# A change to a kernel

A Trainium2 kernel in raw Bass. Each change is traced through the code before it is run; then its result is given, and at the end why.

## The inputs

From the reference program:

~~~python
kernel_name = 'mk_adaln_d1_jaxref_r8_e43f67'
~~~

The reference program's inputs, by name, type and shape:

~~~text
L0_attn_x: float32 [2, 1024, 128]
L0_attn_W_q: float32 [128, 128]
L0_attn_b_q: float32 [128]
L0_attn_W_k: float32 [128, 128]
L0_attn_b_k: float32 [128]
L0_attn_W_v: float32 [128, 128]
L0_attn_b_v: float32 [128]
L0_attn_W_o: float32 [128, 128]
L0_attn_b_o: float32 [128]
L0_ffn_gate_w: float32 [16, 128]
L0_ffn_Wg: float32 [16, 256, 128]
L0_ffn_Wu: float32 [16, 256, 128]
L0_ffn_Wd: float32 [16, 128, 256]
L0_ffn_Ws_g: float32 [256, 128]
L0_ffn_Ws_u: float32 [256, 128]
L0_ffn_Ws_d: float32 [128, 256]
L0_c: float32 [2, 128]
L0_wmod: float32 [128, 768]
~~~

## The kernel

This version passes the check below. Parts that the changes do not touch are left out, as marked.

~~~python
from contextlib import ExitStack
import concourse.bass as bass
from concourse import mybir
P = 128
B, N, D = 2, 1024, 128
H = 16
E, F = 16, 256
CAP = 2 * N // E
FT = F // P
TILES = B * N // P
TPB = N // P
GT = 4
GROUPS = TILES // GT
GPB = GROUPS // B
GN = GT * P
HALF = N // 2
QUARTERS = HALF // P
ROUNDS = CAP // 8
ROWS = 2 * B * E
UNITS = 2 * B
WCOLS = 3 * FT * P
PAIRS = E // 2
PRODUCTS = PAIRS // 2 + 1
WSLOTS = 4
XSLOTS = 2 * UNITS
AHEAD = 6
LN_EPS = 1e-5
# ... lines 28 to 30 left out
ALU = mybir.AluOpType
ACT = mybir.ActivationFunctionType
AX_X = mybir.AxisListType.X
EARLY = {"c": (0, B), "bq": (B, B + 1), "eps": (B + 1, B + 2), "wmod": (B + 2, B + 2 + 6 * D)}
ATTN = {"wq": (0, 128), "wk": (128, 256), "wv": (256, 384), "wo": (384, 512), "bv": (512, 640),
        "bo": (640, 768), "gate": (768, 784)}
CONST = {"ident": (0, 128), "flip": (128, 256), "blocks": (256, 384), "heads": (384, 400),
         "dec": (400, 408), "epsdec": (408, 416)}
MOD_SA, MOD_CA, MOD_GA, MOD_SB, MOD_CB, MOD_GB = range(6)
def adaln_moe_block(nc, x, early, attn, bk_row, const, iota, wexp, out):
    xhat_rows = [nc.dram_tensor(f"xhat_rows{b}", [N, D], F32, kind="Internal").ap() for b in range(B)]
    base_rows = [nc.dram_tensor(f"base_rows{b}", [N, D], F32, kind="Internal").ap() for b in range(B)]
# ... lines 43 to 45 left out
    with ctx:
        def sb(name, shape, dt=F32):
            return ctx.enter_context(nc.sbuf_tensor(name, shape, dt))
        def sem(name):
            return ctx.enter_context(nc.semaphore(name))
        x_sb = sb("x_sb", [P, TILES, D])
        xg = sb("xg", [P, TILES, D])
        early_sb = sb("early_sb", [P, EARLY["wmod"][1]])
        attn_sb = sb("attn_sb", [P, ATTN["gate"][1]])
# ... lines 55 to 61 left out
        ones = sb("ones", [P, GN])
# ... lines 63 to 76 left out
        ga_diag = sb("ga_diag", [P, B, P])
        gb_diag = sb("gb_diag", [P, B, P])
        gb_row = sb("gb_row", [P, B, D])
        wo_gated = sb("wo_gated", [P, B, D])
        bo_gated = sb("bo_gated", [P, B, D])
# ... lines 82 to 89 left out
        qT = sb("qT", [P, TILES, P])
# ... lines 91 to 94 left out
        kv_heads = sb("kv_heads", [P, B, D + H])
        den = sb("den", [P, 2, GT, H])
        rden = sb("rden", [P, 2, GT, H])
        att = sb("att", [P, 2, GT, D])
        attT = sb("attT", [P, 2, GT, P])
        top = sb("top", [P, TILES])
        shifted = sb("shifted", [P, TILES, E])
# ... lines 102 to 131 left out
        y_sb = sb("y_sb", [P, TILES, D])
        def col(t, table, name):
            a, b = table[name]
            return t[:, a:b]
        def group(t, g):
            return t[:, g * GT:(g + 1) * GT, :]
        def tiled(p, width=P):
            return p.rearrange("p (t q) -> p t q", q=width)
        ident, flip = col(const_sb, CONST, "ident"), col(const_sb, CONST, "flip")
        blocks, heads = col(const_sb, CONST, "blocks"), col(const_sb, CONST, "heads")
        dec, epsdec = col(const_sb, CONST, "dec"), col(const_sb, CONST, "epsdec")
        eps_col = col(early_sb, EARLY, "eps")
        wmod_at = EARLY["wmod"][0]
        def modulation(j, b):
            return mod[:, j * B + b:j * B + b + 1]
        def gate_col(which, b):
            return gates[:, which, b:b + 1]
        psum = ctx.enter_context(nc.psum_tensor("psum", [P, 8 * GN], F32))
        def banks(i, n=1):
            return psum[:, i * GN:(i + n) * GN]
        q_ps, k_ps, v_ps = banks(0), banks(1), banks(2)
        kv_ps = (banks(3), banks(0))
        t_ps = (banks(4), banks(5))
        attT_ps = banks(5)
        route_ps = (banks(4), banks(6), banks(7), banks(4))
        o_ps = (banks(6, 2), banks(1, 2))
        y_ps = (banks(3), banks(0))
        mod_ps, ga_ps, warm_ps = banks(6), banks(7), banks(3)
        gb_ps, scoresT_ps = banks(5), banks(4)
        def norm_ps(n):
            return t_ps[n % 2] if n < GROUPS else route_ps[n - GROUPS]
        acc = (banks(0), banks(3), banks(5), banks(4))
        room = (banks(1), banks(2), banks(6), banks(7))
        hid_ps = room
        merge_ps = room[3]
        gu_ps, xeT_ps, eo_ps = room[0:2], room[2], room[3]
        x_in = [sem(f"x_in{g}") for g in range(GROUPS)]
        early_in, attn_in, const_in, bk_in = sem("early_in"), sem("attn_in"), sem("const_in"), sem("bk_in")
        bk_steps = sem("bk_steps")
        iota_in, shared_in = sem("iota_in"), sem("shared_in")
        w_in = [sem(f"w_in{n}") for n in range(WSLOTS)]
        rows_out, base_out = sem("rows_out"), sem("base_out")
        rows_in = [sem(f"rows_in{n}") for n in range(XSLOTS)]
        scattered = [sem(f"scattered{b}") for b in range(B)]
        base_in = [sem(f"base_in{g}") for g in range(GROUPS)]
        y_out = sem("y_out")
        ones_set = sem("ones_set")
        exp_c_done, silu_steps = sem("exp_c_done"), sem("silu_steps")
        mod_mm, ga_mm, mod_steps, gate_steps = sem("mod_mm"), sem("ga_mm"), sem("mod_steps"), sem("gate_steps")
        gadiag_done, gated_done = sem("gadiag_done"), sem("gated_done")
        gbdiag_done, gb_mm, gbrow_done = sem("gbdiag_done"), sem("gb_mm"), sem("gbrow_done")
        xg_done = sem("xg_done")
# ... lines 184 to 186 left out
        xhat_dve, xhat_pool = sem("xhat_dve"), sem("xhat_pool")
        xT_mm, hT_done = sem("xT_mm"), sem("hT_done")
        q_mm, k_mm, v_mm, kv_mm = sem("q_mm"), sem("k_mm"), sem("v_mm"), sem("kv_mm")
        q_done, k_done, v_done = sem("q_done"), sem("k_done"), sem("v_done")
        ksum_done, kvfull_done, kv_done = sem("ksum_done"), sem("kvfull_done"), sem("kv_done")
        o_mm, den_done, rden_done, att_done = sem("o_mm"), sem("den_done"), sem("rden_done"), sem("att_done")
        attT_mm, attT_done = sem("attT_mm"), sem("attT_done")
        y_mm, x1_done = sem("y_mm"), sem("x1_done")
        logit_mm = sem("logit_mm")
        top_done, shift_done, expd_done = sem("top_done"), sem("shift_done"), sem("expd_done")
# ... lines 197 to 208 left out
        MOD_COPIED, MOD_SCALES = 1, 3
        LISTED, MERGED = 1, 8
        BE = B * E
        def halves_b(g):
            return (xhat_act, (g + 1) * GT // 2) if g < GROUPS - 1 else (xhat_dve, (GROUPS + 1) * GT // 2)
        def number(p):
            k, odd = p
            return k * 2 + odd
        def before(p):
            k, odd = p
            return (k, 0) if odd else (k - 1, 1)
        def after(p):
            k, odd = p
            return (k + 1, 0) if odd else (k, 1)
        def x_slot(p, u):
            return p[1] * UNITS + u
        def w_slot(p, u):
            return p[1] * 2 + u // B
        FIRST, LAST = (0, 0), (PAIRS // 2 - 1, 1)
        def same(p, q):
            return isinstance(p[0], int) and p == q
        def by_product(p, u):
            return u >= B and (p[1] == 1 or same(p, FIRST))
        def products_before(p):
            return 0 if same(p, FIRST) else p[0] + 1
        def scatters_before(p, u):
            k, odd = p
            return u // B if same(p, FIRST) else k * 3 + odd * 2 + u // B - 1
        def all_steps(engine, step):
            for u in range(UNITS):
                step(FIRST, u)
            for u in range(UNITS - 1):
                step(after(FIRST), u)
            with engine.Fori(0, PAIRS // 2 - 1) as k:
                step((k, 1), UNITS - 1)
                for u in range(UNITS):
                    step((k + 1, 0), u)
                for u in range(UNITS - 1):
                    step((k + 1, 1), u)
            step(LAST, UNITS - 1)
        block = ctx.enter_context(nc.Block())
        @block.sync
        def _(sp):
            sp.dma_start(group(x_sb, 0), group(x_v, 0)).then_inc(x_in[0], 16)
            sp.dma_start(early_sb[:, :], early).then_inc(early_in, 16)
            sp.dma_start(bk_sb[:, :], bk_row).then_inc(bk_in, 16)
            sp.dma_start(group(x_sb, 1), group(x_v, 1)).then_inc(x_in[1], 16)
            sp.dma_start(const_sb[:, :], const).then_inc(const_in, 16)
            sp.dma_start(attn_sb[:, :], attn).then_inc(attn_in, 16)
            for g in range(2, GROUPS):
                sp.dma_start(group(x_sb, g), group(x_v, g)).then_inc(x_in[g], 16)
            sp.dma_start(wshared[:, :], wexp[E, :, :]).then_inc(shared_in, 16)
            sp.dma_start(iota_sb[:, :], iota).then_inc(iota_in, 16)
            for n in range(WSLOTS):
                sp.dma_start(wring[:, n, :], wexp[n, :, :]).then_inc(w_in[n], 16)
            for g in range(GROUPS):
                rows = slice((g % GPB) * GN, (g % GPB + 1) * GN)
                sp.wait_ge(x1_done, g + 1)
                sp.dma_start(base_rows[g // GPB][rows, :].rearrange("(t p) d -> p t d", p=P), group(xg, g)).then_inc(base_out, 16)
                sp.wait_ge(*halves_b(g))
                sp.wait_ge(xhat_pool, (GROUPS + g + 1) * GT // 2)
                sp.dma_start(xhat_rows[g // GPB][rows, :].rearrange("(t p) d -> p t d", p=P), group(xhat, g)).then_inc(rows_out, 16)
            with sp.Fori(1, PAIRS // 2) as k:
                for n in range(WSLOTS):
                    sp.wait_ge(eo_mm, (k - 1) * 2 * UNITS + B * (n + 1))
                    sp.dma_start(wring[:, n, :], wexp[bass.ds(k * WSLOTS + n, 1), :, :].rearrange("a p n -> p (a n)")).then_inc(w_in[n], 16)
            for g in range(GROUPS):
                if g % GPB == 0:
                    sp.wait_ge(scattered[g // GPB], 16 * (E - PRODUCTS))
                rows = slice((g % GPB) * GN, (g % GPB + 1) * GN)
                sp.dma_start(group(base_sb, g), base_rows[g // GPB][rows, :].rearrange("(t p) d -> p t d", p=P)).then_inc(base_in[g], 16)
            for g in range(GROUPS):
                sp.wait_ge(y_done, g + 1)
                sp.dma_start(group(out_v, g), group(y_sb, g)).then_inc(y_out, 16)
            sp.wait_ge(y_out, 16 * GROUPS)
        @block.gpsimd
        def _(pool):
            def normalise(n, src):
                g = n % GROUPS
                pool.wait_ge(minus_mean_done, n + 1)
                pool.wait_ge(rstd_done, n + 1)
                if n >= GROUPS:
                    pool.wait_ge(xT_mm, g + 1)
                for t in range(GT // 2):
                    m = n * GT + t
                    pool.tensor_scalar(xhat[:, g * GT + t, :], src[:, g * GT + t, :], minus_mean[:, m:m + 1], rstd[:, m:m + 1],
                                       op0=ALU.add, op1=ALU.mult).then_inc(xhat_pool, 1)
            normalise(0, x_sb)
            pool.wait_ge(bk_in, 16)
            pool.tensor_scalar(bk_high[:, :], bk_sb[:, 0:D], 1.0, 0.0, op0=ALU.mult, op1=ALU.add).then_inc(bk_steps, 1)
            pool.tensor_scalar(bk_self[:, :], bk_sb[:, 0:D], bk_sb[:, D + 1:D + 2], 0.0, op0=ALU.mult, op1=ALU.add).then_inc(bk_steps, 1)
            pool.wait_ge(bk_steps, 1)
            pool.tensor_scalar(bk_rest[:, :], bk_high[:, :].bitcast(F32), bk_sb[:, D:D + 1], 0.0, op0=ALU.mult, op1=ALU.add)\
                .then_inc(bk_steps, 1)
            pool.wait_ge(bk_steps, 3)
            pool.tensor_tensor(bk_parts[:, :], bk_self[:, :], bk_rest[:, :], op=ALU.add).then_inc(bk_steps, 1)
            for n in range(1, GROUPS):
                normalise(n, x_sb)
            pool.wait_ge(gated_done, 2)
            for g in range(GROUPS):
                pool.tensor_tensor(group(xg, g), group(x_sb, g),
                                   bo_gated[:, g // GPB:g // GPB + 1, :].to_broadcast([P, GT, D]),
                                   op=ALU.add).then_inc(xg_done, 1)
            pool.wait_ge(gate_steps, 4)
            for b in range(B):
                pool.tensor_scalar(gb_diag[:, b, :], ident, gate_col(1, b), 0.0, op0=ALU.mult, op1=ALU.add).then_inc(gbdiag_done, 1)
            for n in range(GROUPS, 2 * GROUPS):
                normalise(n, xg)
            for c in range(GROUPS):
                for f in range(FT):
# ... lines 319 to 323 left out
                    pool.tensor_tensor(hid_s[:, c % 2, f, :], gelu_s[:, c % 2, f, :], up_s[:, c % 2, f, :],
                                       op=ALU.mult).then_inc(shid_done, 1)
            def expert_batch(n):
                return n // B, n % B
            def gather(n):
                e, b = expert_batch(n)
                if n >= XSLOTS:
                    pool.wait_ge(xeT_mm, n - XSLOTS + 1)
                pool.indirect_dma_start(
                    out=xe[:, n % XSLOTS, :], out_offset=None, in_=xhat_rows[b],
                    in_offset=bass.IndirectOffsetOnAxis(ap=chosen_row[:, e, b:b + 1], axis=0)).then_inc(rows_in[n % XSLOTS], 16)
            def scatter(p, u):
                e, b = number(p) * 2 + u // B, u % B
                if scatters_before(p, u):
                    pool.wait_ge(scattered[b], 16 * scatters_before(p, u))
                pool.wait_ge(weighed_done, scatters_before(p, u) * B + b + 1)
                pool.indirect_dma_start(
                    out=base_rows[b], out_offset=bass.IndirectOffsetOnAxis(ap=chosen_row[:, e, b:b + 1], axis=0),
                    in_=weighed[:, u // B, b, :], in_offset=None, compute_op=ALU.add).then_inc(scattered[b], 16)
            pool.wait_ge(rows_out, 16 * GROUPS)
            pool.wait_ge(base_out, 16 * GROUPS)
# ... lines 345 to 353 left out
        def _(act):
            act.wait_ge(early_in, 16)
            act.activation(exp_c[:, :], col(early_sb, EARLY, "c"), ACT.Exp, scale=-1.0).then_inc(exp_c_done, 1)
            def norm_std(n):
                act.wait_ge(moments_done, (n + 1) * GT)
                act.activation(std[:, n * GT:(n + 1) * GT], moments[:, n * GT:(n + 1) * GT, 1], ACT.Sqrt,
                               bias=eps_col).then_inc(std_done, 1)
            def normalise_b(g):
                n = GROUPS + g
                act.wait_ge(shift_b_done, g + 1)
                act.wait_ge(xT_mm, g + 1)
                for t in range(GT // 2, GT):
                    m = n * GT + t
                    act.activation(xhat[:, g * GT + t, :], xg[:, g * GT + t, :], ACT.Identity, scale=rstd[:, m:m + 1],
                                   bias=shift_b[:, g * GT + t:g * GT + t + 1]).then_inc(xhat_act, 1)
            def modulated(n, scale, shift):
                g = n % GROUPS
                act.wait_ge(xT_mm, n + 1)
                act.activation(group(hT, g), tiled(norm_ps(n)), ACT.Identity, scale=scale[:, g // GPB:g // GPB + 1],
                               bias=modulation(shift, g // GPB)).then_inc(hT_done, 1)
            def modulated_a(g):
                if g == 0:
                    act.wait_ge(mod_steps, MOD_SCALES)
                modulated(g, scale_a, MOD_SA)
            def query(g):
                act.wait_ge(q_mm, g + 1)
                act.activation(group(qT, g), tiled(q_ps), ACT.Relu, bias=col(early_sb, EARLY, "bq")).then_inc(q_done, 1)
            def key(g):
                act.wait_ge(k_mm, g + 1)
                if g >= 2:
                    act.wait_ge(kv_mm, g - 1)
                act.activation(k_sb[:, g % 2, :, :], tiled(k_ps), ACT.Relu).then_inc(k_done, 1)
            norm_std(0)
            norm_std(1)
            modulated_a(0)
            norm_std(2)
            modulated_a(1)
            norm_std(3)
            for g in range(GROUPS):
                query(g)
                key(g)
                if g + 2 < GROUPS:
                    modulated_a(g + 2)
            def attention_out(g):
                act.wait_ge(attT_mm, g + 1)
                if g >= 2:
                    act.wait_ge(y_mm, g - 1)
                act.activation(attT[:, g % 2, :, :], tiled(attT_ps), ACT.Copy).then_inc(attT_done, 1)
            def modulated_b(g):
                modulated(GROUPS + g, scale_b, MOD_SB)
            attention_out(0)
            attention_out(1)
            norm_std(GROUPS)
            attention_out(2)
            normalise_b(0)
            modulated_b(0)
            norm_std(GROUPS + 1)
            normalise_b(1)
            attention_out(3)
            modulated_b(1)
            norm_std(GROUPS + 2)
            normalise_b(2)
            norm_std(GROUPS + 3)
            modulated_b(2)
            modulated_b(GROUPS - 1)
            for b in range(B):
                act.wait_ge(shift_done, (b + 1) * GPB)
                at = slice(b * TPB, (b + 1) * TPB)
                act.activation(expd[:, at, :], shifted[:, at, :], ACT.Exp).then_inc(expd_done, 1)
            act.wait_ge(gb_mm, 1)
            act.activation(gb_row[:, :, :], tiled(gb_ps[:, 0:B * D]), ACT.Copy).then_inc(gbrow_done, 1)
            for c in range(GROUPS):
                for f in range(FT):
                    n = c * FT + f + 1
                    act.wait_ge(sg_mm, n)
                    if c >= 2:
                        act.wait_ge(shid_done, n - 2 * FT)
                    act.activation(gelu_s[:, c % 2, f, :], hid_ps[f], ACT.Gelu).then_inc(sgelu_done, 1)
                    act.wait_ge(su_mm, n)
                    act.activation(up_s[:, c % 2, f, :], hid_ps[FT + f], ACT.Copy).then_inc(sup_done, 1)
            def evacuate_x(p, u):
                b = u % B
                act.wait_ge(xeT_mm, number(p) * UNITS + u + 1)
                act.activation(xeT[:, u, :], xeT_ps[:, u * P:(u + 1) * P], ACT.Identity,
                               scale=scale_b[:, b:b + 1], bias=modulation(MOD_SB, b)).then_inc(xeT_done, 1)
            def gelu(p, u):
                act.wait_ge(gu_mm, number(p) * UNITS + u + 1)
                act.activation(gelu_e[:, u, :, :], tiled(gu_ps[u % 2][:, 0:F]), ACT.Gelu).then_inc(gelu_done, 1)
            def high_part(p, u):
                b = u % B
                act.wait_ge(eo_mm, number(p) * UNITS + u + 1)
                if not same(p, FIRST):
                    act.wait_ge(back_mm, (products_before(p) - 1) * B + b + 1)
                act.activation(eo_hi[:, b, :], eo_ps[:, 0:D], ACT.Copy,
                               scale=chosen_w[:, bass.ds(number(p) * 2 + 1, 1), b]).then_inc(hi_done, 1)
                act.activation(eo_full[:, b, :], eo_ps[:, 0:D], ACT.Copy,
                               scale=chosen_w[:, bass.ds(number(p) * 2 + 1, 1), b]).then_inc(hi_done, 1)
            def step(p, u):
                if u + 1 < UNITS:
                    evacuate_x(p, u + 1)
                elif not same(p, LAST):
                    evacuate_x(after(p), 0)
                gelu(p, u)
                if u == UNITS - 1:
                    if by_product(p, u - 1):
                        high_part(p, u - 1)
                elif u == 0 and not same(p, FIRST) and by_product(before(p), UNITS - 1):
                    high_part(before(p), UNITS - 1)
            def gate_moe(g):
                act.wait_ge(back_mm, B * (PRODUCTS - 1) + g // GPB + 1)
                act.activation(moeT[:, g, :], acc[g], ACT.Copy, scale=gate_col(1, g // GPB)).then_inc(moe_act, 1)
            act.wait_ge(merge_steps, MERGED)
            evacuate_x(FIRST, 0)
# ... lines 467 to 471 left out
        def _(dve):
            dve.memset(ones[:, :], 1.0).then_inc(ones_set, 1)
            dve.wait_ge(ones_set, 1)
            dve.tensor_copy(ones_two[:, :], ones[0:2, 0:P]).then_inc(ones_set, 1)
            def norm_stats(n, src):
                g = n % GROUPS
                for t in range(GT):
                    dve.bn_stats(stats[:, n * GT + t, :], src[:, g * GT + t, :]).then_inc(stats_done, 1)
                for t in range(GT):
                    dve.wait_ge(stats_done, n * GT + t + 1)
                    dve.bn_aggr(moments[:, n * GT + t, :], stats[:, n * GT + t, :]).then_inc(moments_done, 1)
            def norm_factors(n):
                at = slice(n * GT, (n + 1) * GT)
                dve.wait_ge(moments_done, (n + 1) * GT)
                dve.tensor_scalar_mul(minus_mean[:, at], moments[:, at, 0], -1.0).then_inc(minus_mean_done, 1)
                dve.wait_ge(std_done, n + 1)
                dve.reciprocal(rstd[:, at], std[:, at]).then_inc(rstd_done, 1)
                dve.wait_ge(rstd_done, n + 1)
            def normalise(n, src):
                g = n % GROUPS
                norm_factors(n)
                if n >= GROUPS:
                    dve.wait_ge(xT_mm, g + 1)
                for t in range(GT // 2, GT):
                    m = n * GT + t
                    dve.tensor_scalar(xhat[:, g * GT + t, :], src[:, g * GT + t, :], minus_mean[:, m:m + 1], rstd[:, m:m + 1],
                                      op0=ALU.add, op1=ALU.mult).then_inc(xhat_dve, 1)
            def norm_factors_b(g):
                at = slice((GROUPS + g) * GT, (GROUPS + g + 1) * GT)
                norm_factors(GROUPS + g)
                dve.tensor_tensor(shift_b[:, g * GT:(g + 1) * GT], minus_mean[:, at], rstd[:, at], op=ALU.mult)\
                    .then_inc(shift_b_done, 1)
            dve.wait_ge(x_in[0], 16)
# ... lines 505 to 509 left out
            dve.wait_ge(silu_steps, 2)
            dve.tensor_tensor(silu_c[:, :], col(early_sb, EARLY, "c"), sig_c[:, :], op=ALU.mult).then_inc(silu_steps, 1)
            normalise(0, x_sb)
            dve.wait_ge(x_in[1], 16)
# ... lines 514 to 526 left out
            raw = mod[:, :].rearrange("p (j b) -> p j b", b=B)[:, MOD_GA:MOD_GB + 1:MOD_GB - MOD_GA, :]
            dve.tensor_scalar(gate_sign[:, :, :], raw, 0.0, 2.0, op0=ALU.is_ge, op1=ALU.mult).then_inc(gate_steps, 1)
            dve.tensor_scalar(gate_turned[:, :, :], raw, -1.0, 0.25, op0=ALU.mult, op1=ALU.max).then_inc(gate_steps, 1)
            dve.wait_ge(gate_steps, 2)
            dve.scalar_tensor_tensor(gate_size[:, :, :], raw, 0.25, gate_turned[:, :, :], op0=ALU.max, op1=ALU.max)\
                .then_inc(gate_steps, 1)
            dve.wait_ge(gate_steps, 3)
            dve.scalar_tensor_tensor(gates[:, :, :], gate_sign[:, :, :], -1.0, gate_size[:, :, :], op0=ALU.add, op1=ALU.mult)\
                .then_inc(gate_steps, 1)
            dve.wait_ge(gate_steps, 4)
            dve.wait_ge(const_in, 16)
            for b in range(B):
                dve.tensor_scalar_mul(ga_diag[:, b, :], ident, gate_col(0, b)).then_inc(gadiag_done, 1)
            def heads_of(b):
                dve.wait_ge(kv_mm, (b + 1) * GPB)
                dve.tensor_copy(ksum[:, b:b + 1], kv_ps[b][:, D:D + 1]).then_inc(ksum_done, 1)
                dve.wait_ge(ksum_done, b + 1)
                dve.scalar_tensor_tensor(kv_full[:, b, :], col(attn_sb, ATTN, "bv"), ksum[:, b:b + 1],
                                         kv_ps[b][:, 0:D], op0=ALU.mult, op1=ALU.add).then_inc(kvfull_done, 1)
                dve.tensor_scalar_mul(kv_heads[:, b, D:D + H], heads, ksum[:, b:b + 1]).then_inc(kv_done, 1)
                dve.wait_ge(kvfull_done, b + 1)
                dve.tensor_tensor(kv_heads[:, b, 0:D], kv_full[:, b, :], blocks, op=ALU.mult).then_inc(kv_done, 1)
            for g in range(GROUPS):
                if g >= 2:
                    dve.wait_ge(kv_mm, g - 1)
                dec_g = dec[:, (g % GPB) * GT:(g % GPB + 1) * GT].unsqueeze(2)
                dve.tensor_copy(v_sb[:, g % 2, :, D:D + 1], dec_g).then_inc(v_done, 1)
                dve.wait_ge(v_mm, g + 1)
                dve.tensor_tensor(v_sb[:, g % 2, :, 0:D], tiled(v_ps), dec_g.to_broadcast([P, GT, D]),
                                  op=ALU.mult).then_inc(v_done, 1)
                if g == 1:
                    dve.wait_ge(ga_mm, 1)
                    dve.wait_ge(attn_in, 16)
                    for name, gated in (("wo", wo_gated), ("bo", bo_gated)):
                        dve.tensor_tensor(gated[:, :, :], tiled(ga_ps[:, 0:B * D]),
                                          col(attn_sb, ATTN, name).unsqueeze(1).to_broadcast([P, B, D]),
                                          op=ALU.mult).then_inc(gated_done, 1)
                if g == GPB:
                    heads_of(0)
            def divide(g):
                s = g % 2
                dve.wait_ge(o_mm, g + 1)
                if g >= 2:
                    dve.wait_ge(attT_mm, g - 1)
                eps_g = epsdec[:, (g % GPB) * GT:(g % GPB + 1) * GT]
                o = tiled(o_ps[s], 256)
                dve.tensor_tensor(den[:, s, :, :], o[:, :, D:D + H], eps_g.unsqueeze(2).to_broadcast([P, GT, H]),
                                  op=ALU.add).then_inc(den_done, 1)
                dve.wait_ge(den_done, g + 1)
                dve.reciprocal(rden[:, s, :, :], den[:, s, :, :]).then_inc(rden_done, 1)
                dve.wait_ge(rden_done, g + 1)
                dve.tensor_tensor(att[:, s, :, :].rearrange("p t (h k) -> p t h k", h=H),
                                  o[:, :, 0:D].rearrange("p t (h k) -> p t h k", h=H),
                                  rden[:, s, :, :].unsqueeze(3).to_broadcast([P, GT, H, D // H]),
                                  op=ALU.mult).then_inc(att_done, 1)
            def residual(g):
                dve.wait_ge(y_mm, g + 1)
                dve.wait_ge(xg_done, g + 1)
                dve.tensor_tensor(group(xg, g), group(xg, g), tiled(y_ps[g % 2]), op=ALU.add).then_inc(x1_done, 1)
                dve.wait_ge(x1_done, g + 1)
            def soften_in(g):
                at = slice(g * GT, (g + 1) * GT)
                logits = tiled(route_ps[g][:, 0:GT * E], E)
                dve.wait_ge(logit_mm, g + 1)
                dve.tensor_reduce(top[:, at], logits, axis=AX_X, op=ALU.max).then_inc(top_done, 1)
                dve.wait_ge(top_done, g + 1)
                dve.tensor_tensor(shifted[:, at, :], logits, top[:, at].unsqueeze(2).to_broadcast([P, GT, E]),
                                  op=ALU.subtract).then_inc(shift_done, 1)
            def soften_out():
                for b in range(B):
                    at = slice(b * TPB, (b + 1) * TPB)
                    dve.wait_ge(expd_done, b + 1)
                    dve.tensor_reduce(total[:, at], expd[:, at, :], axis=AX_X, op=ALU.add).then_inc(total_done, 1)
                dve.wait_ge(total_done, B)
                dve.reciprocal(rtotal[:, :], total[:, :]).then_inc(rtotal_done, 1)
                dve.wait_ge(rtotal_done, 1)
                for b in range(B):
                    at = slice(b * TPB, (b + 1) * TPB)
                    dve.tensor_tensor(scores[:, :, :, b, :], expd[:, at, :].rearrange("p (h q) e -> p q h e", h=2),
                                      rtotal[:, at].rearrange("p (h q) -> p q h", h=2).unsqueeze(3).to_broadcast([P, QUARTERS, 2, E]),
                                      op=ALU.mult).then_inc(score_done, 1)
            divide(0)
            divide(1)
            heads_of(1)
            residual(0)
            norm_stats(GROUPS, xg)
            divide(2)
            norm_factors_b(0)
            residual(1)
            norm_stats(GROUPS + 1, xg)
            divide(3)
            norm_factors_b(1)
            residual(2)
            norm_stats(GROUPS + 2, xg)
            soften_in(0)
            norm_factors_b(2)
            residual(3)
            norm_stats(GROUPS + 3, xg)
            normalise(GROUPS + 3, xg)
            soften_in(1)
            soften_in(2)
            soften_in(3)
            soften_out()
            dve.wait_ge(scoresT_mm, 1)
            for r in range(ROUNDS):
                at = slice(8 * r, 8 * r + 8)
                now, then = work[:, r % 2, :] if r else scoresT_ps[0:ROWS, :], work[:, (r + 1) % 2, :]
                if r:
                    dve.wait_ge(strike_done, r)
                dve.max(best[:, at], now).then_inc(max_done, 1)
                dve.wait_ge(max_done, r + 1)
                if r < ROUNDS - 1:
                    if r:
# ... lines 640 to 649 left out
            def by_batch(a):
                return a.rearrange("p (b e) -> p b e", b=B)
# ... lines 652 to 657 left out
            dve.wait_ge(merge_steps, LISTED + 3)
            dve.tensor_tensor(place_add[:, :], place_gap[:, :], first_wins[:, :], op=ALU.mult).then_inc(merge_steps, 1)
            dve.wait_ge(merge_steps, LISTED + 5)
            for chosen in (chosen_row, chosen_at):
                dve.tensor_tensor(chosen[:, :, :].rearrange("p e b -> p b e"), by_batch(second_place[:, :]),
                                  by_batch(place_add[:, :]), op=ALU.add).then_inc(merge_steps, 1)
            def way_back(p, b):
                if not same(p, FIRST):
                    dve.wait_ge(back_mm, (products_before(p) - 1) * B + b + 1)
                dve.tensor_scalar(back[:, b, :], iota_sb[:, :], chosen_at[:, bass.ds(number(p) * 2 + 1, 1), b], None,
                                  op0=ALU.is_equal).then_inc(back_done, 1)
            def hidden(p, u):
                dve.wait_ge(gelu_done, number(p) * UNITS + u + 1)
                dve.tensor_tensor(hid_e[:, u, :, :], gelu_e[:, u, :, :], tiled(gu_ps[u % 2][:, F:2 * F]),
                                  op=ALU.mult).then_inc(hid_done, 1)
            def take_out(p, u):
                b = u % B
# ... lines 675 to 679 left out
                else:
# ... lines 681 to 684 left out
                    dve.scalar_tensor_tensor(weighed[:, u // B, b, :], eo_ps[:, 0:D], w, gb_row[:, b, :],
                                             op0=ALU.mult, op1=ALU.mult).then_inc(weighed_done, 1)
            def step(p, u):
                hidden(p, u)
                if u:
                    take_out(p, u - 1)
                elif not same(p, FIRST):
                    take_out(before(p), UNITS - 1)
                if by_product(p, u):
                    way_back(p, u % B)
# ... lines 695 to 701 left out
            def finish(g):
                dve.wait_ge(base_in[g], 16)
                dve.wait_ge(moeT_mm, g + 1)
                dve.tensor_tensor(group(y_sb, g), group(base_sb, g), tiled(room[g]), op=ALU.add).then_inc(y_done, 1)
            for g in range(GROUPS):
                finish(g)
        @block.tensor
        def _(pe):
            pe.wait_ge(ones_set, 1)
            for _ in range(WARM):
                pe.matmul(warm_ps, ones[:, 0:P], ones[:, :], start=True, stop=True)
            pe.wait_ge(silu_steps, 3)
            pe.wait_ge(early_in, 16)
            for j in range(6):
                last = pe.matmul(mod_ps[:, j * B:(j + 1) * B], early_sb[:, wmod_at + j * D:wmod_at + (j + 1) * D],
                                 silu_c[:, :], start=True, stop=True)
            last.then_inc(mod_mm, 1)
            def transposes(n):
                g = n % GROUPS
                pe.wait_ge(xhat_pool, (n + 1) * GT // 2)
                for t in range(GT):
                    if t == GT // 2:
                        if n < GROUPS:
                            pe.wait_ge(xhat_dve, (n + 1) * GT // 2)
                        else:
                            pe.wait_ge(*halves_b(g))
                    last = pe.transpose(norm_ps(n)[:, t * P:(t + 1) * P], xhat[:, g * GT + t, :], ident)
                last.then_inc(xT_mm, 1)
            def query(g):
                pe.wait_ge(hT_done, g + 1)
                if g:
                    pe.wait_ge(q_done, g)
                pe.matmul(tiled(q_ps), col(attn_sb, ATTN, "wq"), group(hT, g), start=True, stop=True).then_inc(q_mm, 1)
            def key(g):
                if g:
                    pe.wait_ge(k_done, g)
                pe.matmul(tiled(k_ps), ones_two[:, :], bk_parts[:, :].unsqueeze(1).to_broadcast([2, GT, D]), start=True, stop=False)
                for t in range(GT):
                    last = pe.matmul(k_ps[:, t * D:(t + 1) * D], hT[:, g * GT + t, :], col(attn_sb, ATTN, "wk"),
                                     start=False, stop=t == GT - 1)
                last.then_inc(k_mm, 1)
            def value(g):
                if g:
                    pe.wait_ge(v_done, 2 * g)
                for t in range(GT):
                    last = pe.matmul(v_ps[:, t * D:(t + 1) * D], hT[:, g * GT + t, :], col(attn_sb, ATTN, "wv"),
                                     start=True, stop=True)
                last.then_inc(v_mm, 1)
            def sum_kv(g):
                pe.wait_ge(k_done, g + 1)
                pe.wait_ge(v_done, 2 * g + 2)
                if g == GPB:
                    pe.wait_ge(q_done, GROUPS)
                for t in range(GT):
                    n = (g % GPB) * GT + t
                    last = pe.matmul(kv_ps[g // GPB][:, 0:D + 1], k_sb[:, g % 2, t, :], v_sb[:, g % 2, t, :],
                                     start=n == 0, stop=n == TPB - 1)
                last.then_inc(kv_mm, 1)
            pe.wait_ge(const_in, 16)
            transposes(0)
            pe.wait_ge(attn_in, 16)
            query(0)
            transposes(1)
            pe.wait_ge(bk_steps, 4)
            key(0)
            pe.wait_ge(hT_done, 1)
            transposes(2)
            value(0)
            for g in range(1, GROUPS):
                query(g)
                key(g)
                if g == 1:
                    pe.wait_ge(hT_done, 2)
                    transposes(3)
                value(g)
                if g == 1:
                    pe.wait_ge(gadiag_done, B)
                    pe.matmul(ga_ps[:, 0:B * D], ones[:, 0:P], ga_diag[:, :, :].rearrange("p b d -> p (b d)"), start=True, stop=True)\
                        .then_inc(ga_mm, 1)
                if g < GROUPS - 1:
                    sum_kv(g - 1)
            def attend(g):
                b = g // GPB
                if g % GPB == 0:
                    pe.wait_ge(kv_done, 2 * b + 2)
                if g == 0:
                    pe.wait_ge(gated_done, 2)
                if g == 1:
                    pe.wait_ge(k_done, GROUPS)
                    pe.wait_ge(v_done, 2 * GROUPS)
                if g >= 2:
                    pe.wait_ge(att_done, g - 1)
                for t in range(GT):
                    last = pe.matmul(o_ps[g % 2][:, t * 256:t * 256 + D + H], qT[:, g * GT + t, :], kv_heads[:, b, :],
                                     start=True, stop=True)
                last.then_inc(o_mm, 1)
            def turn_attention(g):
                pe.wait_ge(att_done, g + 1)
                pe.wait_ge(hT_done, GROUPS)
                if g:
                    pe.wait_ge(attT_done, g)
                for t in range(GT):
                    last = pe.transpose(attT_ps[:, t * P:(t + 1) * P], att[:, g % 2, t, :], ident)
                last.then_inc(attT_mm, 1)
            def project(g):
                pe.wait_ge(attT_done, g + 1)
                if g < 2:
                    pe.wait_ge(kvfull_done, g + 1)
                else:
                    pe.wait_ge(x1_done, g - 1)
                for t in range(GT):
                    last = pe.matmul(y_ps[g % 2][:, t * D:(t + 1) * D], attT[:, g % 2, t, :], wo_gated[:, g // GPB, :],
                                     start=True, stop=True)
                last.then_inc(y_mm, 1)
            def route(g):
                pe.wait_ge(hT_done, GROUPS + g + 1)
                for t in range(GT):
                    last = pe.matmul(route_ps[g][:, t * E:(t + 1) * E], hT[:, g * GT + t, :], col(attn_sb, ATTN, "gate"),
                                     start=True, stop=True)
                last.then_inc(logit_mm, 1)
            def shared_gate(c, f):
                if c:
                    pe.wait_ge(sgelu_done, (c - 1) * FT + f + 1)
                pe.matmul(tiled(hid_ps[f]), wshared[:, f * P:(f + 1) * P], group(hT, c), start=True, stop=True).then_inc(sg_mm, 1)
            def shared_up(c, f):
                if c:
                    pe.wait_ge(sup_done, (c - 1) * FT + f + 1)
                pe.matmul(tiled(hid_ps[FT + f]), wshared[:, (FT + f) * P:(FT + f + 1) * P], group(hT, c),
                          start=True, stop=True).then_inc(su_mm, 1)
            def shared_down(c):
                pe.wait_ge(shid_done, (c + 1) * FT)
                for f in range(FT):
                    last = pe.matmul(acc[c], wshared[:, (2 * FT + f) * P:(2 * FT + f + 1) * P], hid_s[:, c % 2, f, :],
                                     start=f == 0, stop=False, skip_group_check=True)
                last.then_inc(sdown_mm, 1)
            attend(0)
            sum_kv(GROUPS - 2)
            attend(1)
            turn_attention(0)
            sum_kv(GROUPS - 1)
            project(0)
            turn_attention(1)
            attend(2)
            project(1)
            attend(3)
            turn_attention(2)
            transposes(GROUPS)
            project(2)
            route(0)
            turn_attention(3)
            pe.wait_ge(att_done, GROUPS)
            transposes(GROUPS + 1)
            project(3)
            route(1)
            pe.wait_ge(shared_in, 16)
            shared_gate(0, 0)
            transposes(GROUPS + 2)
            route(2)
            pe.wait_ge(shift_done, 1)
            transposes(GROUPS + 3)
            route(3)
            shared_gate(0, 1)
            pe.wait_ge(score_done, B)
            for q in range(QUARTERS):
                last = pe.transpose(scoresT_ps[0:ROWS, q * P:(q + 1) * P], scores[:, q, :, :, :].rearrange("p h b e -> p (h b e)"), ident)
            last.then_inc(scoresT_mm, 1)
            pe.wait_ge(gbdiag_done, B)
            pe.wait_ge(attT_done, GROUPS)
            pe.matmul(gb_ps[:, 0:B * D], ones[:, 0:P], gb_diag[:, :, :].rearrange("p b d -> p (b d)"), start=True, stop=True)\
                .then_inc(gb_mm, 1)
            pe.wait_ge(shift_done, GROUPS - 1)
            shared_up(0, 0)
            shared_up(0, 1)
            for c in range(1, GROUPS):
# ... lines 876 to 880 left out
                if c == 1:
                    pe.wait_ge(x1_done, GROUPS)
                if c < GROUPS - 1:
                    shared_down(c - 1)
# ... lines 885 to 889 left out
            for k in range(2):
                last = pe.matmul(merge_ps[:, (4 + k) * BE:(5 + k) * BE], flip, lists[:, k, 1, :], start=True, stop=True)
            last.then_inc(flip_mm, 1)
            pe.wait_ge(gbrow_done, 1)
            shared_down(GROUPS - 2)
            shared_down(GROUPS - 1)
            def turn(p, u, first=False):
                pe.wait_ge(rows_in[x_slot(p, u)], (p[0] + 1) * 16)
                if not first:
                    pe.wait_ge(xeT_done, number(p) * UNITS + u)
                pe.transpose(xeT_ps[:, u * P:(u + 1) * P], xe[:, x_slot(p, u), :], ident).then_inc(xeT_mm, 1)
            def gate_up(p, u):
                if u % B == 0:
                    pe.wait_ge(w_in[w_slot(p, u)], (p[0] + 1) * 16)
                pe.wait_ge(xeT_done, number(p) * UNITS + u + 1)
                for j in range(2 * FT):
                    last = pe.matmul(gu_ps[u % 2][:, j * P:(j + 1) * P], wring[:, w_slot(p, u), j * P:(j + 1) * P], xeT[:, u, :],
                                     start=True, stop=True)
                last.then_inc(gu_mm, 1)
            def down(p, u):
                pe.wait_ge(hid_done, number(p) * UNITS + u + 1)
                if u or not same(p, FIRST):
                    q, v = (p, u - 1) if u else (before(p), UNITS - 1)
                    if by_product(q, v):
                        pe.wait_ge(hi_done, (products_before(q) * B + v % B + 1) * 2)
                    else:
                        pe.wait_ge(weighed_done, scatters_before(q, v) * B + v % B + 1)
                for f in range(FT):
                    last = pe.matmul(eo_ps[:, 0:D], hid_e[:, u, f, :],
                                     wring[:, w_slot(p, u), (2 * FT + f) * P:(2 * FT + f + 1) * P], start=f == 0, stop=f == FT - 1)
                last.then_inc(eo_mm, 1)
            def put_back(p, b):
                pe.wait_ge(lo_done, products_before(p) * B + b + 1)
                pe.wait_ge(back_done, products_before(p) * B + b + 1)
                for k, part in enumerate((eo_hi, eo_lo)):
                    for c in range(GPB):
                        last = pe.matmul(acc[b * GPB + c], part[:, b, :], back[:, b, c * GN:(c + 1) * GN],
                                         start=False, stop=same(p, LAST) and k == 1, skip_group_check=True)
                last.then_inc(back_mm, 1)
            def step(p, u):
                if u + 1 < UNITS:
                    turn(p, u + 1)
                elif not same(p, LAST):
                    turn(after(p), 0)
                gate_up(p, u)
                if u:
                    down(p, u - 1)
                elif not same(p, FIRST):
                    down(before(p), UNITS - 1)
                if u < B and not same(p, FIRST) and by_product(before(p), B):
                    put_back(before(p), u)
# ... lines 941 to 943 left out
            def token_major(g):
                for t in range(GT):
                    last = pe.transpose(room[g][:, t * P:(t + 1) * P], moeT[:, g, t * P:(t + 1) * P], ident)
                last.then_inc(moeT_mm, 1)
# ... lines 948 to 956 left out
WARM = 3
LATE_ROUND = 10
def kernel(L0_attn_x, L0_attn_W_q, L0_attn_b_q, L0_attn_W_k, L0_attn_b_k, L0_attn_W_v, L0_attn_b_v, L0_attn_W_o,
# ... lines 960 to 965 left out
    def a(v):
        return np.asarray(v)
    def wide(v):
        return np.broadcast_to(a(v)[None, :], (P, D))
# ... lines 970 to 972 left out
    bk_row = np.concatenate([np.tile(a(L0_attn_b_k), (2, 1)), np.array([[1, 0], [-1, 1]], f32)], axis=1)
# ... lines 974 to 980 left out
    iota = np.tile(np.arange(N, dtype=f32), (P, 1))
    def expert_layout(wg, wu, wd):
        n = wg.shape[0]
        gate_up = np.concatenate([wg.transpose(0, 2, 1), wu.transpose(0, 2, 1)], axis=2)
        down = wd.transpose(0, 2, 1).reshape(n, FT, P, D).transpose(0, 2, 1, 3).reshape(n, P, FT * D)
        return np.concatenate([gate_up, down], axis=2)
# ... lines 987 to 992 left out
    args = [nc.dram_tensor(k, v.shape, F32, kind="ExternalInput").ap() for k, v in arrays.items()]
    args.append(nc.dram_tensor("out_y", (B, N, D), F32, kind="ExternalOutput").ap())
# ... lines 995 to 998 left out
~~~

## The check

Each version is built for the chip and then run in the instruction-level simulator with its race detector on. The run must end, and the outputs must be finite and agree with the reference within bounds. A version can fail by a data race, a semaphore race, a deadlock, NaN or inf, wrong values, a read of memory that it has not written, or a refusal by the build. The simulator fills memory that was never written with NaN and refuses most reads of bytes that still belong to an earlier tile.

## Change 1, to the kernel above

~~~diff
--- before.py
+++ after.py
@@ -154,8 +154,8 @@
         t_ps = (banks(4), banks(5))
         attT_ps = banks(5)
         route_ps = (banks(4), banks(6), banks(7), banks(4))
-        o_ps = (banks(6, 2), banks(1, 2))
-        y_ps = (banks(3), banks(0))
+        o_ps = (banks(6, 2), banks(6, 2), banks(1, 2), banks(6, 2))
+        y_ps = (banks(3), banks(3), banks(0), banks(3))
         mod_ps, ga_ps, warm_ps = banks(6), banks(7), banks(3)
         gb_ps, scoresT_ps = banks(5), banks(4)
         def norm_ps(n):
@@ -404,10 +404,10 @@
             attention_out(0)
             attention_out(1)
             norm_std(GROUPS)
-            attention_out(2)
             normalise_b(0)
             modulated_b(0)
             norm_std(GROUPS + 1)
+            attention_out(2)
             normalise_b(1)
             attention_out(3)
             modulated_b(1)
@@ -546,7 +546,7 @@
                 dve.tensor_scalar_mul(kv_heads[:, b, D:D + H], heads, ksum[:, b:b + 1]).then_inc(kv_done, 1)
                 dve.wait_ge(kvfull_done, b + 1)
                 dve.tensor_tensor(kv_heads[:, b, 0:D], kv_full[:, b, :], blocks, op=ALU.mult).then_inc(kv_done, 1)
-            for g in range(GROUPS):
+            def value(g):
                 if g >= 2:
                     dve.wait_ge(kv_mm, g - 1)
                 dec_g = dec[:, (g % GPB) * GT:(g % GPB + 1) * GT].unsqueeze(2)
@@ -554,22 +554,13 @@
                 dve.wait_ge(v_mm, g + 1)
                 dve.tensor_tensor(v_sb[:, g % 2, :, 0:D], tiled(v_ps), dec_g.to_broadcast([P, GT, D]),
                                   op=ALU.mult).then_inc(v_done, 1)
-                if g == 1:
-                    dve.wait_ge(ga_mm, 1)
-                    dve.wait_ge(attn_in, 16)
-                    for name, gated in (("wo", wo_gated), ("bo", bo_gated)):
-                        dve.tensor_tensor(gated[:, :, :], tiled(ga_ps[:, 0:B * D]),
-                                          col(attn_sb, ATTN, name).unsqueeze(1).to_broadcast([P, B, D]),
-                                          op=ALU.mult).then_inc(gated_done, 1)
-                if g == GPB:
-                    heads_of(0)
             def divide(g):
                 s = g % 2
                 dve.wait_ge(o_mm, g + 1)
                 if g >= 2:
                     dve.wait_ge(attT_mm, g - 1)
                 eps_g = epsdec[:, (g % GPB) * GT:(g % GPB + 1) * GT]
-                o = tiled(o_ps[s], 256)
+                o = tiled(o_ps[g], 256)
                 dve.tensor_tensor(den[:, s, :, :], o[:, :, D:D + H], eps_g.unsqueeze(2).to_broadcast([P, GT, H]),
                                   op=ALU.add).then_inc(den_done, 1)
                 dve.wait_ge(den_done, g + 1)
@@ -582,7 +573,7 @@
             def residual(g):
                 dve.wait_ge(y_mm, g + 1)
                 dve.wait_ge(xg_done, g + 1)
-                dve.tensor_tensor(group(xg, g), group(xg, g), tiled(y_ps[g % 2]), op=ALU.add).then_inc(x1_done, 1)
+                dve.tensor_tensor(group(xg, g), group(xg, g), tiled(y_ps[g]), op=ALU.add).then_inc(x1_done, 1)
                 dve.wait_ge(x1_done, g + 1)
             def soften_in(g):
                 at = slice(g * GT, (g + 1) * GT)
@@ -605,17 +596,28 @@
                     dve.tensor_tensor(scores[:, :, :, b, :], expd[:, at, :].rearrange("p (h q) e -> p q h e", h=2),
                                       rtotal[:, at].rearrange("p (h q) -> p q h", h=2).unsqueeze(3).to_broadcast([P, QUARTERS, 2, E]),
                                       op=ALU.mult).then_inc(score_done, 1)
+            value(0)
+            value(1)
+            dve.wait_ge(ga_mm, 1)
+            dve.wait_ge(attn_in, 16)
+            for name, gated in (("wo", wo_gated), ("bo", bo_gated)):
+                dve.tensor_tensor(gated[:, :, :], tiled(ga_ps[:, 0:B * D]),
+                                  col(attn_sb, ATTN, name).unsqueeze(1).to_broadcast([P, B, D]),
+                                  op=ALU.mult).then_inc(gated_done, 1)
+            heads_of(0)
+            value(2)
             divide(0)
             divide(1)
-            heads_of(1)
+            value(3)
             residual(0)
             norm_stats(GROUPS, xg)
-            divide(2)
+            heads_of(1)
             norm_factors_b(0)
             residual(1)
             norm_stats(GROUPS + 1, xg)
+            divide(2)
+            norm_factors_b(1)
             divide(3)
-            norm_factors_b(1)
             residual(2)
             norm_stats(GROUPS + 2, xg)
             soften_in(0)
@@ -767,32 +769,19 @@
             pe.wait_ge(hT_done, 1)
             transposes(2)
             value(0)
-            for g in range(1, GROUPS):
-                query(g)
-                key(g)
-                if g == 1:
-                    pe.wait_ge(hT_done, 2)
-                    transposes(3)
-                value(g)
-                if g == 1:
-                    pe.wait_ge(gadiag_done, B)
-                    pe.matmul(ga_ps[:, 0:B * D], ones[:, 0:P], ga_diag[:, :, :].rearrange("p b d -> p (b d)"), start=True, stop=True)\
-                        .then_inc(ga_mm, 1)
-                if g < GROUPS - 1:
-                    sum_kv(g - 1)
             def attend(g):
                 b = g // GPB
                 if g % GPB == 0:
                     pe.wait_ge(kv_done, 2 * b + 2)
                 if g == 0:
                     pe.wait_ge(gated_done, 2)
-                if g == 1:
+                elif g == 2:
                     pe.wait_ge(k_done, GROUPS)
                     pe.wait_ge(v_done, 2 * GROUPS)
-                if g >= 2:
-                    pe.wait_ge(att_done, g - 1)
+                else:
+                    pe.wait_ge(att_done, min(g, 2))
                 for t in range(GT):
-                    last = pe.matmul(o_ps[g % 2][:, t * 256:t * 256 + D + H], qT[:, g * GT + t, :], kv_heads[:, b, :],
+                    last = pe.matmul(o_ps[g][:, t * 256:t * 256 + D + H], qT[:, g * GT + t, :], kv_heads[:, b, :],
                                      start=True, stop=True)
                 last.then_inc(o_mm, 1)
             def turn_attention(g):
@@ -805,12 +794,12 @@
                 last.then_inc(attT_mm, 1)
             def project(g):
                 pe.wait_ge(attT_done, g + 1)
-                if g < 2:
-                    pe.wait_ge(kvfull_done, g + 1)
+                if g % 2 == 0:
+                    pe.wait_ge(kvfull_done, g // 2 + 1)
                 else:
-                    pe.wait_ge(x1_done, g - 1)
+                    pe.wait_ge(x1_done, g // 2 + 1)
                 for t in range(GT):
-                    last = pe.matmul(y_ps[g % 2][:, t * D:(t + 1) * D], attT[:, g % 2, t, :], wo_gated[:, g // GPB, :],
+                    last = pe.matmul(y_ps[g][:, t * D:(t + 1) * D], attT[:, g % 2, t, :], wo_gated[:, g // GPB, :],
                                      start=True, stop=True)
                 last.then_inc(y_mm, 1)
             def route(g):
@@ -834,18 +823,34 @@
                     last = pe.matmul(acc[c], wshared[:, (2 * FT + f) * P:(2 * FT + f + 1) * P], hid_s[:, c % 2, f, :],
                                      start=f == 0, stop=False, skip_group_check=True)
                 last.then_inc(sdown_mm, 1)
+            query(1)
+            key(1)
+            pe.wait_ge(hT_done, 2)
+            transposes(3)
+            value(1)
+            pe.wait_ge(gadiag_done, B)
+            pe.matmul(ga_ps[:, 0:B * D], ones[:, 0:P], ga_diag[:, :, :].rearrange("p b d -> p (b d)"), start=True, stop=True)\
+                .then_inc(ga_mm, 1)
+            sum_kv(0)
+            query(2)
+            sum_kv(1)
+            key(2)
+            value(2)
             attend(0)
-            sum_kv(GROUPS - 2)
+            query(3)
+            key(3)
+            turn_attention(0)
             attend(1)
-            turn_attention(0)
-            sum_kv(GROUPS - 1)
+            value(3)
             project(0)
+            sum_kv(2)
             turn_attention(1)
+            sum_kv(3)
+            project(1)
             attend(2)
-            project(1)
+            transposes(GROUPS)
             attend(3)
             turn_attention(2)
-            transposes(GROUPS)
             project(2)
             route(0)
             turn_attention(3)
~~~

### Trace

1. The diff in order:
 - `o_ps` is indexed by group: banks 6-7, 6-7, 1-2, 6-7. `y_ps` becomes banks 3, 3, 0, 3.
 - ScalarE: `attention_out(2)` moves after `norm_std(GROUPS + 1)`.
 - VectorE: the value loop becomes `value(g)`. The gated work and `heads_of(0)` move out of it; `divide` and `residual` use index `g`.
 - VectorE calls: values, heads, divides and residuals are interleaved anew.
 - TensorE: the group loop is removed. `attend` and `project` get new waits, and the calls are issued in a new order.

2. Do both heads of bank 6-7 reuse stay ordered? `attend(1)` waits `att_done >= min(1,2)` = 1. `divide(0)` reads `o` for `den`, waits `den_done` and `rden_done`, then reads `o` again and increments `att_done` to 1, so both reads are over. `attend(3)` waits `att_done >= 2`, set by `divide(1)`, the last reader. For `attend(0)`, bank 7 held `ga_ps`, whose readers give `gated_done` 2, and that is waited on. Bank 6 held `mod_ps`; part of its evacuation is in left-out lines, but `gates` depends on `mod` and all of that precedes the gated work in the VectorE stream.

3. Banks 1-2 for `attend(2)`: its branch waits `k_done >= 4` and `v_done >= 8`. `k_done` 4 is ScalarE's last read of bank 1. Each `value(g)` adds 2, so 8 is the read of bank 2 in `value(3)`. The next writers are `shared_gate(0, 0)` on bank 1 and `shared_gate(0, 1)` on bank 2, both after `pe.wait_ge(att_done, GROUPS)`. Ordered.

4. Bank 3: `sum_kv(0)` and `sum_kv(1)` write it, and `heads_of(0)` reads it, ending its PSUM reads with `kvfull_done` 1. `project(0)`: g % 2 == 0, waits `kvfull_done >= 1`. `project(1)` waits `x1_done >= 1//2+1` = 1, the read by `residual(0)`. `project(3)` waits `x1_done >= 2`, the read by `residual(1)`. The later `acc[1]` write comes after `x1_done >= GROUPS`. All three reuses have the right reader.

5. Bank 0: query groups use it through `query(3)`. `sum_kv(2)` has `g == GPB` and waits `q_done >= 4`. `heads_of(1)` waits `kv_mm >= 4`, and its last bank read gives `kvfull_done` 2. `project(2)` waits `2//2+1` = 2. `residual(2)` reads it for `x1_done` 3, and `acc[0]` is written after `x1_done >= 4` at `c == 1`. No gap.

6. Accumulation groups: does `query(2)` between `sum_kv(0)` and `sum_kv(1)` disturb the open sum in bank 3? It writes bank 0. Between `sum_kv(2)` and `sum_kv(3)` only `turn_attention(1)` runs, on bank 5. The Trainium skill's PSUM page states that a first matmul clears bits only in its own bank, so neither open sum loses them.

7. First part of the schedule, for deadlock. TensorE reaches `sum_kv(0)` with `k_done` 1 and `v_done` 2, then `query(2)` needs `hT_done` 3 and `q_done` 2. ScalarE gives these through `modulated_a(2)` and `query(1)`, both before any need for `kv_mm`. `sum_kv(1)` needs `v_done` 4, which VectorE's `value(0)`, `value(1)` give. `heads_of(0)` then gets `kv_mm` 2. TensorE's `key(2)` and `value(2)` need `k_done` 2 and `v_done` 4, so they do not depend on `heads_of(0)`. VectorE's `value(2)` gets `v_mm` 3 before TensorE needs anything from `divide(0)`.

8. Middle: `attend(0)` gets `kv_done` 2. `query(3)` needs `hT_done` 4, from `modulated_a(3)`; `key(3)` needs `k_done` 3, and ScalarE's `key(2)` needs `k_mm` 3 and `kv_mm` 1. `turn_attention(0)` needs `att_done` 1. `value(3)` on TensorE needs `v_done` 6, given before `divide(0)`. `project(0)` needs `attT_done` 1; ScalarE gets there after `key(3)`, with `k_mm` 4 and `kv_mm` 2 already issued. `divide(1)` gets `o_mm` 2, then VectorE's `value(3)` gives `v_done` 8 for `sum_kv(3)`. `residual(0)` gets `y_mm` 1 and `xg_done` 1, which GpSimd gives after `gated_done` 2. `project(1)` is satisfied.

9. Could the moved `attention_out(2)` close a cycle? `heads_of(1)` needs `kv_mm` 4, issued before `project(1)`, so `attend(2)` gets `kv_done` 4. `norm_factors_b(0)` needs `std_done` 5: ScalarE's `norm_std(4)` follows `attention_out(1)` and needs the moments of `norm_stats(4)`, which precede it on VectorE. `transposes(4)` needs `xhat_pool` 10 and `xhat_act` 2, available from there. `modulated_b(0)` follows with `xT_mm` 5. `norm_std(5)` needs `norm_stats(5)`, which needs `y_mm` 2, already issued. Then `attention_out(2)` needs `attT_mm` 3 from `turn_attention(2)`, which needs `att_done` 3 from `divide(2)`; that sits before `norm_factors_b(1)` and needs `o_mm` 3. No cycle.

10. Last part: `norm_factors_b(1)` gets `std_done` 6. `divide(3)` needs `o_mm` 4 and `attT_mm` 2. `residual(2)` gets `y_mm` 3 from `project(2)` with `attT_done` 3. `soften_in(0)` needs `route(0)`, which needs `hT_done` 5. ScalarE's `normalise_b(1)` gets `shift_b_done` 2; `attention_out(3)` gets `attT_mm` 4 after `att_done` 4. `transposes(5)` gets `xhat_act` 4 and bank 6 after `att_done` 4. `modulated_b(1)` then releases `norm_std(6)`, and `norm_factors_b(2)` proceeds. `residual(3)` gets `y_mm` 4. `transposes(7)` on bank 4 waits `shift_done >= 1` and `xhat_dve` 10 = 8+2. The stream drains.

11. SBUF slots. `v_sb` slot 0 in `value(2)`: `kv_mm >= 1`; slot 1 in `value(3)`: `kv_mm >= 2`; `k_sb` has the same values. `att` slot 0 in `divide(2)` waits `attT_mm >= 1`, slot 1 waits 2; each also implies the earlier `att_done`, which covers `rden`. `attT` slot 0 in `attention_out(2)` waits `y_mm >= 1`, slot 1 waits 2. `qT`: `attend(0)` follows `q_done >= 2` at `query(2)`, `attend(1)` follows 3 at `query(3)`, and the others follow 4 at `sum_kv(2)`. Is `hT` group 0 still being read when `modulated_b(0)` rewrites it? Its `xT_mm >= 5` comes from a transpose issued after `value(3)`, and the Trainium skill says matmuls complete in program order, so the reads are over.

12. Bank 5: `turn_attention(0)` waits `hT_done >= 4`, covering `modulated_a(3)`; later turns wait `attT_done >= g`. Bank 4: `transposes(4)` follows that same wait, and `route(0)` waits `hT_done >= 5`. Semaphores incremented on VectorE keep one producer and the ascending group order, so each threshold still names the same group. `heads_of` and the nested `value` are defined before their calls, and no operand has a new shape or memory.

13. The riskiest new access is `attend(3)` writing banks 6-7 while `divide(2)` may run. That one reads banks 1-2, and `att_done >= 2` closes the earlier reads. Next is `project(3)` on bank 3, closed by `x1_done >= 2`. No fault appears in the printed lines; the forecast is a pass, with residual risk in a long-range ordering.

Verdict before the run: it passes the check (chance of passing: 92 in 100).

### Result

The version passed the check.

## Why change 1 passed

A near version deadlocked:

~~~text
DeadlockException: Deadlock detected!
simulate(): machine quiescent with 27 timeline(s) still parked — deadlock:
  Core 0: PE waits for ACT, ACT waits for PE.
  The program has branches, so an instruction said to be still to come may never run.
  Core 0: PE is stuck at I-1510 (Matmult, kernel.py:730): xhat_act (Sem151) is 0 and must be >= 2. ACT I-516 (Activation, kernel.py:367) would add 1, but comes 3 instructions after I-512, where ACT is stuck; 5 more instructions would add to it.
  Core 0: ACT is stuck at I-512 (EventSemaphore, just before kernel.py:401): attT_mm (Sem170) is 2 and must be
~~~

From that version to this one:

~~~diff
--- before.py
+++ after.py
@@ -405,8 +405,8 @@
             attention_out(1)
             norm_std(GROUPS)
-            attention_out(2)
             normalise_b(0)
             modulated_b(0)
             norm_std(GROUPS + 1)
+            attention_out(2)
             normalise_b(1)
             attention_out(3)
~~~

The dangerous place is the new TensorE order `attend(2)`, `transposes(GROUPS)`, `attend(3)`, `turn_attention(2)`. Inside `transposes(GROUPS)`, `pe.wait_ge(*halves_b(g))` needs `xhat_act` >= 2, and only ScalarE's `normalise_b(0)` gives those two increments.

In the near version ScalarE ran `attention_out(2)` first. Its `act.wait_ge(attT_mm, g + 1)` needs 3, and the third increment comes from `turn_attention(2)`, behind the transposes on TensorE. The message shows this: PE is stuck with `xhat_act` 0 against 2, and ACT is stuck with `attT_mm` at 2. The needed value is cut off in the message; the code makes it 3.

Here `attention_out(2)` follows `normalise_b(0)`, `modulated_b(0)` and `norm_std(GROUPS + 1)`. None of these needs `attT_mm` 3. `normalise_b(0)` needs `shift_b_done` 1, and `norm_std(GROUPS + 1)` needs the moments that follow `residual(1)`, whose `y_mm` 2 comes from `project(1)`, issued earlier. In the old kernel the same ScalarE order was safe because TensorE issued `turn_attention(2)` before `transposes(GROUPS)`.

The deciding rule comes from the code and the message: each engine's stream stops at an unmet wait, so no increment it needs may lie behind another stream's wait for an increment that itself lies behind this unmet wait.

The trace in hindsight. The forecast was right. Step 9 decided it: it asked whether the moved `attention_out(2)` could close a cycle and followed `attT_mm` 3, `xhat_act` 2, `std_done` 5 and `y_mm` 2 to their producers. Its numbers recount correctly. Step 13 named `attend(3)` on banks 6-7 as the riskiest access, while the near version's run shows that the ScalarE order was at least as fragile. Step 2 rested partly on left-out lines for the evacuation of `mod_ps`. The pass settles, for the simulator, the doubt about long-range ordering; a chip run is not run.

To carry over. When a change moves a TensorE step ahead of another across engines, check on the engine that feeds both that the increments the earlier step needs are not queued behind a wait on the later one.
